# A change to a kernel

A Trainium2 kernel in Tile for eight cores. Each change is traced through the code before it is run; then its result is given, and at the end why.

## The inputs

From the reference program:

~~~python
kernel_name = 'mk_sandwich_d1_jaxref_r4_68d77b'
~~~

The reference program's inputs, by name, type and shape, before any split over the cores:

~~~text
L0_attn_x: bfloat16 [2, 4096, 256]
L0_attn_W_in: bfloat16 [256, 1024]
L0_attn_conv_w: bfloat16 [512, 1, 4]
L0_attn_conv_b: bfloat16 [512]
L0_attn_W_xproj: bfloat16 [512, 48]
L0_attn_W_dt: bfloat16 [16, 512]
L0_attn_b_dt: bfloat16 [512]
L0_attn_A_log: bfloat16 [512, 16]
L0_attn_D_skip: bfloat16 [512]
L0_attn_W_out: bfloat16 [512, 256]
L0_ffn_router: bfloat16 [256, 8]
L0_ffn_experts_gate: bfloat16 [8, 256, 128]
L0_ffn_experts_up: bfloat16 [8, 256, 128]
L0_ffn_experts_down: bfloat16 [8, 128, 256]
L0_ffn_shared_gate: bfloat16 [256, 256]
L0_ffn_shared_up: bfloat16 [256, 256]
L0_ffn_shared_down: bfloat16 [256, 256]
~~~

## The kernel

This version passes the check below. Parts that the changes do not touch are left out, as marked.

~~~python
import numpy as np
import concourse.bass as bass
import concourse.tile as tile
from concourse import mybir
from concourse.masks import make_identity
from concourse.expressions import smax
from collections import defaultdict
from contextlib import ExitStack
BF = mybir.dt.bfloat16
F32 = mybir.dt.float32
ALU = mybir.AluOpType
AF = mybir.ActivationFunctionType
NCH = 4
CH = 1024
TT = 128
EPS = 1e-5
EO = (0, 1, 2, 3, 8, 9, 4, 5, 6, 7)
DAB = 8
TOL = 0.3
DELTA = 0.15
COLS = 3500
WARM = 26
LAT = 0.12
ENG = mybir.EngineType
def input_shard_spec():
    q = ("core_b", "hbm")
    return {
        "L0_attn_W_dt": (None, q),
        "L0_attn_b_dt": (q,),
        "L0_attn_A_log": (q, None),
        "L0_attn_D_skip": (q,),
    }
class Vt:
    def __init__(self, mk, tag=None, bufs=0):
        self.mk, self.tag, self.bufs = mk, tag, bufs
        self.t = mk() if tag is None and mk is not None else None
        self.alloc = tag is None
        self.ops, self.writers = [], []
    def __getitem__(self, k):
        return self.t[k]
class Half:
    def __init__(self, v, b):
        self.v, self.b = v, b
    def __getitem__(self, k):
        return self.v.t[:, self.b][k]
class Op:
    pass
class Sched:
    def __init__(self):
        self.ops = []
    def __call__(self, eng, cost, fn, r=(), w=(), key=0.0, after=(), dma=0.0, lat=0.0):
        o = Op()
        o.alts = eng if isinstance(eng, dict) else {eng: cost}
        o.pen, o.prev = {}, None
        o.tset, o.settab, o.lock = None, None, 0
        o.crit, o.keepwarm, o.warm, o.cols = False, False, False, None
        o.fn, o.key, o.dma, o.lat, o.fin, o.users = fn, key, dma, lat, None, []
        r = [v.v if isinstance(v, Half) else v for v in r]
        w = [v.v if isinstance(v, Half) else v for v in w]
        o.vts = list(dict.fromkeys(r + w))
        deps = set(a for a in after if a is not None)
        for v in r:
            deps.update(v.writers)
# ... lines 64 to 71 left out
    def run(self):
# ... lines 73 to 77 left out
        for o in left:
            for d in o.deps:
                d.users.append(o)
            if o.prev is not None:
                o.nd += 1
                o.prev.users.append(o)
        ready = [o for o in left if o.nd == 0]
        nleft = len(left)
        def slot(o):
            t = 0.0
            for v in o.vts:
                if not v.alloc:
                    q = tags.setdefault(v.tag, [])
                    if len(q) >= v.bufs:
                        for u in q[len(q) - v.bufs].ops:
                            if u.fin is None:
                                return None
                            t = max(t, u.fin + LAT)
            return t
        pe, started, cur, lock = [], False, None, 0
        while nleft:
            best, cand, crit = {}, [], {}
            for o in ready:
                if o.tset is not None and o.tset != cur or o.settab and lock:
                    continue
                t = slot(o)
# ... lines 104 to 119 left out
            for e, st, o, c in cand:
                if not o.crit and st + c > crit.get(e, 1e9) + TOL:
                    continue
                sc = (o.key, st)
                if st <= emn[e] + DELTA and (e not in best or sc < best[e][0]):
                    best[e] = (sc, st, o, c)
            assert best, [(o.fn, o.key) for o in ready]
            e, (sc, st, o, c) = min(best.items(), key=lambda kv: kv[1][1])
            if o.keepwarm:
                started = True
            if o.settab:
                cur = o.settab
            lock += o.lock
            if o.warm and started:
# ... lines 134 to 136 left out
                for v in o.vts:
                    v.alloc = True
                continue
            for v in o.vts:
                if not v.alloc:
                    v.alloc = True
                    tags[v.tag].append(v)
                    v.t = v.mk()
            if e == "T":
# ... lines 146 to 151 left out
                else:
                    o.fn()
                pe.append((st + c, o.cols if o.cols is not None else c * 1950))
            elif len(o.alts) > 1:
                o.fn(e)
            else:
# ... lines 158 to 160 left out
            if o.dma:
                dmafree = max(dmafree, st + c + 1.2) + o.dma
                o.fin = dmafree + 0.6
            o.fin += o.lat + (.1 if e == "T" else 0)
            o.st = st
            ready.remove(o)
# ... lines 167 to 172 left out
def kernel(tc, ins, outs):
    nc = tc.nc
    V, G, S, T, Y = nc.vector, nc.gpsimd, nc.scalar, nc.tensor, nc.sync
# ... lines 176 to 180 left out
    xd = [nc.dram_tensor(f"xd{c}", [96, 2, 8, 64], BF) for c in range(NCH)]
    db = nc.dram_tensor("db", [128, 8, 1024], BF)
    od = [nc.dram_tensor(f"od{c}", [8, 128, 512], BF) for c in range(NCH)]
    with ExitStack() as es:
# ... lines 185 to 194 left out
        uz2 = [const.tile([128, 8, 256], BF, name=f"uzr{c}") for c in range(2)]
        dg2 = [const.tile([128, 8, 1024], BF, name=f"dgr{c}") for c in range(2)]
        uz_r = [uz2[c % 2] for c in range(NCH)]
        dg_r = [dg2[c % 2] for c in range(NCH)]
        yg_r = [const.tile([128, 8, TT], BF, name=f"ygr{c}") for c in range(NCH)]
        xt = [const.tile([128, 2, 256], BF, name=f"xt{c}") for c in range(NCH)]
        xh = const.tile([48, 256], BF, name="xh")
        hmask = const.tile([48, 1], F32, name="hmask")
        xv = x.rearrange("b (c g t) d -> c g t b d", c=NCH, g=2)
        ENGS = {"V": V, "G": G, "S": S}
        O = Sched()
        NS = 16 * NCH
        BB = (0, 1)
        FG = ((0, 512), (512, 512), (1024, 256))
        def C(mk):
            return Vt(mk)
        def W(shape, dt, name, bufs=2, pool=work, tag=None):
            tag = tag or name
            return Vt(lambda: pool.tile(shape, dt, name=name, tag=tag, bufs=bufs), (pool.name if hasattr(pool, "name") else id(pool), tag), bufs)
        def PG(shape, dt, name):
            return Vt(lambda: psg.tile(shape, dt, name=name, tag="g"), "psg", 2)
        def PD(shape, dt, name):
            return Vt(lambda: psd.tile(shape, dt, name=name, tag="dbu"), "psd", 2)
        def D(q, cost, dma, fn, r=(), w=(), key=0.0, after=()):
            return O(q, cost, fn, r, w, key, after, dma=dma)
        class Mark:
            def __init__(self):
                self.writers, self.ops, self.alloc = [], [], True
        XT = [Mark() for _ in range(NCH)]
        XH, HM = Mark(), Mark()
        def load_x(c, key):
            for g in range(2):
                D("Y", .4, .2, lambda g=g: Y.dma_start(out=xt[c][g * 64:(g + 1) * 64], in_=xv[c, g, bass.ds(pid * 64, 64)]), w=[XT[c]], key=key)
# ... lines 228 to 234 left out
        W_in_sb = C(lambda: work.tile([128, 2, 512], BF, name="W_in_sb", tag="dA", bufs=DAB))
        D("S", .1, .8, lambda: S.dma_start(out=W_in_sb[:], in_=ins["L0_attn_W_in"][:, 0:512].rearrange("(k p) c -> p k c", p=128)), w=[W_in_sb], key=-100)
        cw = C(lambda: work.tile([128, 512, 4], BF, name="cw", tag="dA", bufs=DAB))
        D("G", .5, 1.5, lambda: G.dma_start(out=cw[:], in_=ins["L0_attn_conv_w"].rearrange("c o k -> (o c k)").partition_broadcast(128)), w=[cw], key=-101)
        def ctile(shape, dt, name):
            return C(lambda: const.tile(shape, dt, name=name))
# ... lines 241 to 260 left out
        DBZ = Mark()
        def mkid():
            make_identity(nc, ident[:])
# ... lines 264 to 276 left out
        def load_late(after):
            D("Y", .6, .8, lambda: Y.dma_start(out=Wout[:], in_=ins["L0_attn_W_out"].rearrange("(j p) m -> p j m", p=128)), w=[Wout], key=-1, after=after)
            D("Y", .6, .1, lambda: Y.dma_start(out=Wr[:], in_=ins["L0_ffn_router"].rearrange("(k p) e -> p k e", p=128)), w=[Wr], key=-1, after=after)
            for w, (en, sn) in enumerate((("L0_ffn_experts_gate", "L0_ffn_shared_gate"), ("L0_ffn_experts_up", "L0_ffn_shared_up"))):
                for k in range(2):
                    D("Y", .6, .8, lambda w=w, k=k, en=en: Y.dma_start(out=Wgu[:, w, k, 0:1024].rearrange("p (e f) -> p e f", e=8),
                                                                       in_=ins[en][:, k * 128:(k + 1) * 128, :].rearrange("e p f -> p e f")), w=[Wgu], key=1.5, after=after)
                D("Y", .6, .4, lambda w=w, sn=sn: Y.dma_start(out=Wgu[:, w, :, 1024:1280], in_=ins[sn].rearrange("(k p) f -> p k f", p=128)), w=[Wgu], key=1.5, after=after)
            D("Y", .6, 1.5, lambda: Y.dma_start(out=Wd[:, 0:8, :], in_=ins["L0_ffn_experts_down"].rearrange("e p h -> p e h")), w=[Wd], key=2.5, after=after)
            D("Y", .6, .4, lambda: Y.dma_start(out=Wd[:, 8:10, :], in_=ins["L0_ffn_shared_down"].rearrange("(k p) h -> p k h", p=128)), w=[Wd], key=2.5, after=after)
# ... lines 287 to 294 left out
        O("V", .1, lambda: V.tensor_copy(cb32[:], cb16[:]), r=[cb16], w=[cb32], key=-68)
        for k0, s0 in ((0, 32), (32, 0), (64, 0)):
            O("V", .1, lambda k0=k0, s0=s0: V.tensor_copy(Wx96[:, :, k0:k0 + 16], Wx[:, :, s0:s0 + 16]), r=[Wx, Wx96], w=[Wx96], key=-60)
        O("V", .1, lambda: V.tensor_copy(bd32[:], bd16[:]), r=[bd16], w=[bd32], key=-30)
        O("V", .1, lambda: V.tensor_copy(ds32[:], ds16[:]), r=[ds16], w=[ds32], key=-29)
# ... lines 300 to 302 left out
        EXPSET, SILUSET, SPSET = "natural_log_exp_and_others", "silu_and_others", "softplus"
        def tab(name, key, after):
            o = O("S", 1.28, lambda: S.preload_act_table_set(name), key=key, after=after)
            o.settab = name
            return o
        def A(cost, fn, w, **kw):
            hold = w is not None and w != "any"
            o = O("S", cost, fn, after=list(kw.pop("after", ())) + ([expon.get(w)] if hold else []), w=kw.pop("wr", ()), **kw)
            o.tset = EXPSET
            if hold:
                win[w].append(o)
            return o
        def B(cost, fn, w, on, **kw):
            o = O("S", cost, fn, after=list(kw.pop("after", ())) + [on], w=kw.pop("wr", ()), **kw)
            blk[w].append(o)
            return o
        class LN:
            def __init__(self, name, key, w, p=128):
                self.st = W([128, 2, 6], F32, name + "st", tag="lnst", bufs=6)
                self.mv = W([128, 2, 2], F32, name + "mv", tag="lnmv", bufs=6)
                self.rs = W([128, 2, 1], F32, name + "rs", tag="lnrs", bufs=6)
                self.nb = W([128, 2, 1], F32, name + "nb", tag="lnnb", bufs=6)
                self.key, self.w, self.p = key, w, p
            def stats(self, i, src, dep):
                p = self.p
                def f():
                    V.bn_stats(self.st[:p, i, :], src())
                    V.bn_aggr(self.mv[:p, i, :], self.st[:p, i, :])
                O("V", .44, f, r=dep, w=[self.st, self.mv], key=self.key)
            def rstd(self, i0=0, i1=2, nb=True):
                p = self.p
                def f():
                    S.activation(self.rs[:p, i0:i1], self.mv[:p, i0:i1, 1:2], AF.Ln, bias=epst[:p, 0:1])
                    S.activation(self.rs[:p, i0:i1], self.rs[:p, i0:i1], AF.Exp, scale=-0.5)
                if self.w == "G":
                    def pv():
                        G.tensor_tensor(self.rs[:p, i0:i1], self.mv[:p, i0:i1, 1:2], mhalf[:p, i0:i1], ALU.pow)
# ... lines 340 to 342 left out
                    def pw():
                        G.tensor_scalar(self.rs[:p, i0:i1], self.mv[:p, i0:i1, 1:2], EPS, None, ALU.add)
                        G.tensor_tensor(self.rs[:p, i0:i1], self.rs[:p, i0:i1], mhalf[:p, i0:i1], ALU.pow)
# ... lines 346 to 348 left out
                    def g():
                        V.scalar_tensor_tensor(self.nb[:, i0:i1], self.mv[:, i0:i1, 0:1], -1.0, self.rs[:, i0:i1], ALU.mult, ALU.mult)
                    O("V", .08, g, r=[self.mv, self.rs], w=[self.nb], key=self.key + .2)
                return o
            def cent(self, i, dst, src, r, w):
                return O("V", .34, lambda: V.tensor_scalar(dst(), src(), self.mv[:self.p, i, 0:1], None, ALU.subtract), r=list(r) + [self.mv], w=w, key=self.key + .2)
            def scale_add(self, i, dst, src, add, r, w, after=()):
                return O("V", .34, lambda: V.scalar_tensor_tensor(dst(), src(), self.rs[:self.p, i, 0:1], add(), ALU.mult, ALU.add), r=list(r) + [self.rs], w=w,
                         key=self.key + .3, after=after)
            def apply(self, engs, i, dst, src, r, w, key=None):
                p = self.p
                def f(e=None):
                    e = e or next(iter(engs))
                    if e == "V":
                        V.tensor_scalar(dst(), src(), self.mv[:p, i, 0:1], self.rs[:p, i, 0:1], ALU.subtract, ALU.mult)
                    elif e == "S":
                        S.activation(dst(), src(), AF.Identity, scale=self.rs[:p, i, 0:1], bias=self.nb[:p, i, 0:1])
                    else:
                        G.tensor_scalar(dst(), src(), self.rs[:p, i, 0:1], self.nb[:p, i, 0:1], ALU.mult, ALU.add)
# ... lines 368 to 372 left out
        cc = es.enter_context(tc.collective(
            replica_groups=[list(range(8))],
            shared_outs=[t[:] for t in uz2] + [t[:] for t in dg2] + [t[:] for t in yg_r] + [t[:] for t in xd] + [t[:] for t in od],
            sems=5 * NCH + 2))
        def send(i, dst, src, **kw):
            return i, dst, cc.remote_dma_broadcast_einops(dst, src, remote_sem=cc.sems[i], **kw)
        def recv(tok, **kw):
            i, dst, inc = tok
            cc.wait_inc(cc.sems[i], inc, acquire=[dst], **kw)
        ST = [dict() for _ in range(NCH)]
        def F_ln(c, k, w):
            st = ST[c]
            l = LN("l1", k, w)
            xn = W([128, 2, 256], BF, "xn")
# ... lines 387 to 392 left out
            def trp():
                for kk in range(2):
                    for b in BB:
                        T.transpose(tp[:, kk, b, :], xn[:, b, kk * 128:(kk + 1) * 128], ident[:])
            O("T", .35, trp, r=[xn, ident], w=[tp], key=k + .4)
            xnT = st["xnT"] = W([128, 2, 2, 2, 67], BF, "xnT")
            O({"S": .62, "V": .62} if c < 2 else {"S": .62, }, 0, lambda e="S": (S.copy if e == "S" else V.tensor_copy)(xnT[:].rearrange("p k b g t -> p (k b g) t")[:, :, 3:67],
                                                            tp[:].rearrange("p k b (g t) -> p (k b g) t", g=2)), r=[tp], w=[xnT], key=k + .5)
            O("V", .15, lambda: V.tensor_copy(xnT[:].rearrange("p k b g t -> p (k b) g t")[:, :, :, 0:3],
                                              haloT[:].rearrange("p k (b c g i) -> p (k b) c g i", b=2, c=NCH, g=2)[:, :, c]), r=[haloT], w=[xnT], key=k + .6)
        def F_proj(c, k, w, on):
            st = ST[c]
            us = st["us"] = W([128, 8, 2, 128], BF, "us")
            U, Z = st["U"], st["Z"] = Mark(), Mark()
            xnT = st["xnT"]
            usv = lambda: us[:].rearrange("p (b j) w t -> p j w b t", b=2)
            for i in range(4):
                ww, jj = divmod(i, 2)
                kk = k + i * .3 + (.6 if i >= 2 else 0)
                ps = PG([128, 2, 2, 128], F32, "fps") if not (c == 0 and i < 2) else PD([128, 2, 2, 2, 128], F32, "fpd")
                pv = (lambda ps=ps: ps[:]) if not (c == 0 and i < 2) else (lambda ps=ps: ps[:, 0])
                def mm(pv=pv, ww=ww, jj=jj, j2=0, ns=()):
                    ps = pv()
                    j = jj * 2 + j2
                    if ww == 0:
                        for n in ns:
                            T.matmul(ps[:, j2], W4[:, n // 2, n % 2, j * 128:(j + 1) * 128],
                                     xnT[:, n % 2].rearrange("p b g t -> p (b g) t")[:, :, n // 2:n // 2 + 64],
                                     start=(n == 0), stop=(n == 7))
                    else:
                        for q in range(2):
                            T.matmul(ps[:, j2], Wz[:, q, j * 128:(j + 1) * 128],
                                     xnT[:, q].rearrange("p b g t -> p (b g) t")[:, :, 3:67], start=(q == 0), stop=(q == 1))
# ... lines 426 to 442 left out
        def F_x(c, k):
            st = ST[c]
            us, U = st["us"], st["U"]
            us_ = us
            xp = PG([96, 2, 128], F32, "xp")
            def mx():
                usv = us[:].rearrange("p (b j) w t -> p j w b t", b=2)
                for j in range(4):
                    T.matmul(xp[:], Wx96[:, j, :], usv[:, j, 0], start=(j == 0), stop=(j == 3))
# ... lines 452 to 454 left out
            def mb():
                for b in BB:
                    for j in range(4):
                        T.matmul(pb[:, b, :], us[:, b * 4 + j, 0, :], Wx[:, j, 16:32], start=(j == 0), stop=(j == 3))
            O("T", .25, mb, r=[U, Wx], w=[pb], key=k + .1).vts.append(us)
            us.ops.append(O.ops[-1])
            xo = W([96, 2, 128], BF, "xo", bufs=1)
            xs = st["xs"] = W([96, 2, 4, 128], BF, "xs", bufs=1)
            bs = W([128, 2, 4, 16], BF, "bs")
            O("S", .4, lambda: S.copy(xo[0:64], xp[0:64]), r=[xp], w=[xo], key=k + .1)
            O("V", .34, lambda: V.tensor_tensor(xo[64:96], xp[64:96], xo[32:64], ALU.subtract), r=[xp, xo], w=[xo], key=k + .3)
            O("V", .36, lambda: V.tensor_copy(xs[:], xo[:].unsqueeze(2).to_broadcast([96, 2, 4, 128])), r=[xo], w=[xs], key=k + .35)
            O("S", .3, lambda: S.copy(bs[:], pb[:].unsqueeze(2).to_broadcast([128, 2, 4, 16])), r=[pb], w=[bs], key=k + .2)
            DB = st["DB"] = Mark()
            prev = ST[c - 1]["sd"] if c else None
            DBH = st["DBH"] = [Mark(), Mark()]
            for nh in range(2):
                for g in range(2):
                    D("Y", .4, .25, lambda g=g, nh=nh: Y.dma_start(
                        out=bass.AP(db, g * 64 * 8192 + nh * 512, [[8192 + 8, 64], [1024, 8], [1, 8]]),
                        in_=bs[g * 64:g * 64 + 64, :, :, nh * 8:nh * 8 + 8].rearrange("p b q n -> p (b q) n")),
                      r=[bs, DBZ], w=[DB, DBH[nh]], key=k + .4 + .1 * nh, after=[prev])
        def F_send(c, k, gate, dgate=()):
            st = ST[c]
            XD, UZ, DG = st["XD"], st["UZ"], st["DG"] = Mark(), Mark(), [Mark(), Mark()]
            xs, us = st["xs"], st["us"]
            sx = D("G", .1, .6, lambda: recv(send(5 * c, xd[c][:], xs[:].rearrange("p b q (g t) -> p (b q) g t", g=2), rearrange="R p S g t -> S p g R t")),
              r=[xs], w=[XD], key=k, after=gate)
            sx.lat = 1.0
            dts = st["dts"] = W([48, CH], BF, "dts", bufs=1)
            D("Y", .4, .4, lambda: Y.dma_start(out=dts[:], in_=xd[c][32:80].rearrange("p g r t -> p (g r t)")), r=[XD], w=[dts], key=k + .05)
            D("G", .1, 1.5, lambda: recv(send(5 * c + 1, uz_r[c][:], us[:].rearrange("p s w t -> p s (w t)"), rearrange="R p S f -> S p R f")),
              r=[us, st["Z"]], w=[UZ], key=k + .1, after=list(gate) + [sx]).lat = 1.0
            da = list(gate)
            if c == 0:
                dchk = W([48, 1], BF, "dchk", bufs=1)
                da.append(O("G", .1, lambda: G.tensor_copy(dchk[:], dts[:, 0:1]), r=[dts], w=[dchk], key=k + .2))
            for nh in range(2):
                hs = slice(nh * 512, nh * 512 + 512)
                if c == 0:
                    da.append(st["sd"]) if nh else None
                    st["sd"] = D("G", .1, 2.95, lambda hs=hs, nh=nh: recv(send(21 if nh else 4, dg_r[c][:, :, hs], db[:, :, hs], rearrange="R p S f -> S p R f")),
                                 r=[st["DBH"][nh]], w=[DG[nh]], key=k + .3, after=list(da))
                    st["sd"].lat = .6
            if c:
                st["sd"] = D("G", .1, 5.9, lambda: recv(send(5 * c + 4, dg_r[c][:], db[:], rearrange="R p S f -> S p R f")),
                             r=[st["DB"], dts], w=DG, key=k + 1, after=da)
                st["sd"].lat = .6
        def D_sp(c, k, w, on):
            st = ST[c]
            dl = st["delta"] = W([128, CH], F32, "delta")
            v = W([128, 8, 128], BF, "v", bufs=1)
            for hf in range(2):
                sl = slice(hf * 512, hf * 512 + 512)
                dp = PG([128, 512], F32, "dp")
                O("T", .27, lambda dp=dp, sl=sl: T.matmul(dp[:], Wdt[:], st["dts"][:, sl], start=True, stop=True), r=[st["dts"], Wdt], w=[dp], key=k, after=[on])
                B(.62, lambda dp=dp, sl=sl: S.activation(dl[:, sl], dp[:], AF.Softplus, bias=bd32[:, 0:1]), w, on, r=[dp, bd32], wr=[dl], key=k + .1)
                O({"V": .62} if c == 0 else {"G": 1.1}, 0,
                  lambda e="V" if c == 0 else "G", sl=sl, hf=hf: ENGS[e].tensor_tensor(v[:, :, hf * 64:hf * 64 + 64], dl[:, sl].rearrange("p (r t) -> p r t", r=8),
                                                              uz_r[c][:, :, hf * 64:hf * 64 + 64], ALU.mult), r=[dl, st["UZ"]], w=[v], key=k + 1)
            vp = PG([128, 8, 128], BF, "vp")
            def tr():
                for r in range(8):
                    T.transpose(vp[:, r, :], v[:, r, :], ident[:])
            O("T", .53, tr, r=[v], w=[vp], key=k + 1.5)
            vT = st["vT"] = W([128, 8, 128], BF, "vT")
            O({"S": 1.05, "V": 1.1} if c == 0 else {"S": 1.05}, 0, lambda e="S": (S.copy if e == "S" else V.tensor_copy)(vT[:], vp[:]), r=[vp], w=[vT], key=k + 1.7)
        EXPO, CT, DA, DP, HP, HC, YA, HL = {}, {}, {}, {}, {}, {}, {}, {}
        HM_, CL, EX = {}, [None], [None]
        def E_chunk(c, n0, n1, w):
            dl = ST[c]["delta"]
            for n in range(n0, n1):
                dA = DA[16 * c + n] = W([128, CH], F32, "dA", bufs=DAB)
                A(1.06, lambda dA=dA, n=n: S.activation(dA[:], dl[:], AF.Exp, scale=Aneg[:, n:n + 1]), w, r=[dl, Aneg], wr=[dA], key=16 * c + n - 12)
                O.ops[-1].prev, EX[0] = EX[0], O.ops[-1]
        def S_chunk(c):
            st = ST[c]
            vT = st["vT"]
            yp = st["yp"] = Vt(lambda: psy.tile([128, 2, 512], F32, name="yp"), "yp", 1)
            hl = HL[c] = W([128, 16], BF, "hls")
            hm = HM_[c] = [Mark() for _ in range(8)]
            def dskip():
                for hf in BB:
                    T.matmul(yp[:, hf, :], Ddiag[:], uz_r[c][:, :, hf * 64:hf * 64 + 64], start=True, stop=False)
            YA = []
            ya = O("T", .53, dskip, r=[st["UZ"], Ddiag], w=[yp], key=16 * c + 1)
            for n in range(16):
                s = 16 * c + n
                if n % 2 == 0:
                    ct = CT[s // 2] = W([128, 2, CH], BF, "Cbc", bufs=3, pool=big)
                    if s == 0:
                        O("G", .1, lambda ct=ct: G.memset(ct[:, 0, 0:2], 0.0), w=[ct], key=-20, after=[ST[0]["sd"]])
                    cl = D("Y", .4, 1.6, lambda ct=ct, n=n: Y.dma_start(out=ct[:], in_=xd[c][n:n + 2].rearrange("n g r t -> n (g r t)").partition_broadcast(128)),
                      r=[st["XD"], ct], w=[ct], key=s - 3.5, after=[ST[0]["sd"]] if c == 0 else [])
                    cl.prev, CL[0] = CL[0], cl
                    h = HP[s // 2] = W([128, 2, CH], BF, "h", bufs=3, pool=big)
                dA = DA[s]
                dp = PD([128, 2, 512], F32, "dbu")
                def fill(nd=0, dp=dp, n=n):
                    for m in range(nd):
                        T.matmul(dp[:, 0, :], ident[:], zt[:, 0:512], start=True, stop=True)
                    dgv = dg_r[c][:].rearrange("p r (h t n) -> p r h n t", h=2, n=8)
                    for r in range(8):
                        for g in range(2):
                            T.matmul(dp[:, g, r * 64:r * 64 + 64], vT[g * 64:g * 64 + 64, r, :],
                                     dgv[g * 64:g * 64 + 64, r, n // 8, n % 8, :], start=True, stop=True)
                fo = O("T", .28, fill, r=[vT, st["DG"][n // 8]], w=[dp], key=s - 2)
                fo.crit, fo.keepwarm, fo.cols = True, True, 512
                hlp = HL.get(c - 1)
                O("V", 2.24, lambda h=h, dA=dA, dp=dp, n=n: V.tensor_tensor_scan(
                    h[:, n % 2, :], dA[:], dp[:].rearrange("p g f -> p (g f)"), 0.0 if c == 0 else hlp[:, n:n + 1], ALU.mult, ALU.add),
                  r=[dA, dp] + ([HM_[c - 1][n // 2]] if hlp else []), w=[h], key=s)
                if hlp:
                    O.ops[-1].vts.append(hlp)
                    hlp.ops.append(O.ops[-1])
                hc = W([128, CH], BF, "hc", bufs=3)
                if s == NS - 1:
                    for g in BB:
                        ho = O("V", .34, lambda g=g, hc=hc, h=h, ct=ct, n=n: V.tensor_tensor(hc[:, g * 512:(g + 1) * 512], h[:, n % 2, g * 512:(g + 1) * 512],
                                                                                      ct[:, n % 2, g * 512:(g + 1) * 512], ALU.mult), r=[h, ct], key=-100)
                        ho.vts.append(hc)
                        ya = O("T", .27, lambda g=g, hc=hc: T.matmul(yp[:, g, :], ident[:], hc[:, g * 512:(g + 1) * 512], start=False, stop=True), r=[], key=-100, after=[ya, ho])
                        ya.vts += [hc, yp]
                        YA.append(ya)
                    break
                O({"G": 2.1, "V": .62}, 0, lambda e, hc=hc, h=h, ct=ct, n=n: ENGS[e].tensor_tensor(hc[:], h[:, n % 2, :], ct[:, n % 2, :], ALU.mult),
                  r=[h, ct], w=[hc], key=s + .1 if s < NS - 2 else -100).pen = {"V": 0.0 if s >= NS - 2 else 5.0}
                if n % 2 and c < NCH - 1:
                    O("S", .12, lambda h=h, n=n: S.copy(hl[:, n - 1:n + 1], h[:, :, CH - 1]), r=[h], w=[hm[n // 2]], key=s - 30)
                    O.ops[-1].vts.append(hl)
                    hl.ops.append(O.ops[-1])
                def yacc(hc=hc, n=n):
                    for hf in BB:
                        T.matmul(yp[:, hf, :], ident[:], hc[:, hf * 512:(hf + 1) * 512], start=False, stop=(n == 15))
                ya = O("T", .53, yacc, r=[hc], w=[yp], key=s + 1 if s < NS - 3 else -100, after=[ya])
            yg = W([128, 8, 128], BF, "yg", bufs=1)
            k = 16 * c + 9 if c < NCH - 1 else -100
            for g in BB:
                O("V", .62, lambda g=g: V.tensor_tensor(yg[:, :, g * 64:g * 64 + 64], yp[:, g].rearrange("p (r t) -> p r t", r=8),
                                                   uz_r[c][:, :, 128 + g * 64:192 + g * 64], ALU.mult), r=[st["UZ"]] + ([] if YA else [yp]), w=[yg], key=k, after=YA[g:g + 1])
                if YA:
                    O.ops[-1].vts.append(yp)
            YS, YR = Mark(), Mark()
            st["YR"] = YR
            def sy():
                st["ytok"] = send(5 * c + 2, yg_r[c][:], yg[:], rearrange="R p S t -> S p R t")
            st["sy"] = D("G", .1, .75, sy, r=[yg], w=[YS], key=k + .1)
            st["sy"].lat = 1.5
            st["yw"] = O("G", .1, lambda: recv(st["ytok"], block_collective=c < NCH - 1), r=[YS], w=[YR], key=k + .2)
        def P_a(c, k, w):
            st = ST[c]
            tail = c == NCH - 1
            op = (PD if tail else PG)([128, 2, 256], F32, "op")
            def mo(b):
                for q in range(4):
                    T.matmul(op[:, b, :], yg_r[c][:, b * 4 + q, :], Wout[:, q, :], start=(q == 0), stop=(q == 3))
            if tail:
                x1 = st["x1"] = W([128, 2, 256], F32, "x1")
                xn2 = W([128, 2, 256], BF, "xn2", bufs=1)
                xc = W([128, 2, 256], F32, "xc", bufs=1)
                MO, X1, XN = ([Mark(), Mark()] for _ in range(3))
                st["XN"] = XN
                l2 = [LN("l2", k + b, w) for b in BB]
                l3 = [LN("l3", k + b + 2, w) for b in BB]
                for b in BB:
                    O("T", .53, lambda b=b: mo(b), r=[st["YR"], Wout], w=[MO[b]], key=k).vts.append(op)
                    op.ops.append(O.ops[-1])
                for b in BB:
                    l2[b].stats(b, lambda b=b: op[:, b, :], [MO[b]])
                    op.ops.append(O.ops[-1])
                    l2[b].rstd(b, b + 1, nb=False)
                    oc = l2[b].cent(b, lambda b=b: xc[:, b, :], lambda b=b: op[:, b, :], [MO[b]], [])
                    oc.vts.append(xc)
                    op.ops.append(oc)
                    oa = l2[b].scale_add(b, lambda b=b: x1[:, b, :], lambda b=b: xc[:, b, :], lambda b=b: xt[c][:, b, :], [XT[c]], [X1[b]], after=[oc])
                    oa.vts += [xc, x1]
                    x1.writers.append(oa)
                    l3[b].stats(b, lambda b=b: x1[:, b, :], [X1[b]])
                    st["l3r", b] = l3[b].rstd(b, b + 1, nb=False)
                    l3[b].apply({"V": .34}, b, lambda b=b: xn2[:, b, :], lambda b=b: x1[:, b, :], [X1[b]], [XN[b]]).vts.append(xn2)
                st["xn2"] = xn2
                return
            for b in BB:
                O("T", .53, lambda b=b: mo(b), r=[st["YR"], Wout], w=[op], key=k)
                O.ops[-1].tset, O.ops[-1].lock = EXPSET, 1
            l2 = LN("l2", k + .5, w)
            for b in BB:
                l2.stats(b, lambda b=b: op[:, b, :], [op])
            st["l2r"] = l2.rstd(nb=True)
            st["l2r"].lock = -2
            x1 = st["x1"] = W([128, 2, 256], F32, "x1")
            for b in BB:
                l2.apply({"S": .5}, b, lambda b=b: x1[:, b, :], lambda b=b: op[:, b, :], [op], [x1])
            for b in BB:
                O("G", .65, lambda b=b: G.tensor_tensor(x1[:, b, :], x1[:, b, :], xt[c][:, b, :], ALU.add), r=[x1, XT[c]], w=[x1], key=k + 1)
            l3 = LN("l3", k + 1.5, w)
            xn2 = W([128, 2, 256], BF, "xn2", bufs=1)
            for b in BB:
                l3.stats(b, lambda b=b: x1[:, b, :], [x1])
            l3.rstd(nb=True)
            for b in BB:
                l3.apply({"S": .5}, b, lambda b=b: xn2[:, b, :], lambda b=b: x1[:, b, :], [x1], [xn2])
            st["xn2"] = xn2
        def P_b(c, k, w):
            st = ST[c]
            xn2 = st["xn2"]
            tail = c == NCH - 1
            xT = st["xT"] = W([128, 2, 2, 128], BF, "xT", bufs=1)
            tp = PG([128, 2, 2, 128], BF, "tp2")
            for bs in ((0,), (1,)) if tail else (BB,):
                def tr(bs=bs):
                    for q in range(2):
                        for b in bs:
                            T.transpose(tp[:, q, b, :], xn2[:, b, q * 128:(q + 1) * 128], ident[:])
                tro = O("T", .17 * len(bs), tr, r=[st["XN"][bs[0]]] if tail else [xn2], w=[tp], key=k + 2)
                if tail:
                    tro.vts.append(xn2)
                    tpo = O("S" if bs[0] == 0 else "V", .41, lambda e=S.copy if bs[0] == 0 else V.tensor_copy, b=bs[0]: e(xT[:, :, b, :], tp[:, :, b, :]), w=[xT], key=k + 2.1, after=[tro])
                    tpo.vts.append(tp)
                    tp.ops.append(tpo)
                else:
                    O("S", .62, lambda: S.copy(xT[:], tp[:]), r=[tp], w=[xT], key=k + 2.1)
            lg = PG([128, 2, 8], F32, "lg")
            def ml():
                for b in BB:
                    for q in range(2):
                        T.matmul(lg[:, b, :], xT[:, q, b, :], Wr[:, q, :], start=(q == 0), stop=(q == 1))
            O("T", .25, ml, r=[xT, Wr], w=[lg], key=k + 2.2)
            m8, nm = W([128, 2, 8], F32, "m8"), W([128, 2], F32, "nm")
            lgs, ex, sm = W([128, 2, 8], F32, "lgs"), W([128, 2, 8], F32, "ex"), W([128, 2], F32, "sm")
            rc, co = W([128, 2], F32, "rc"), W([128, 2, 8], F32, "co")
            st["co"] = co
            def rt():
                V.tensor_copy(lgs[:], lg[:])
                for b in BB:
                    V.max(m8[:, b, :], lgs[:, b, :])
                if tail:
                    for b in BB:
                        V.tensor_scalar(sh[:, b, :], lgs[:, b, :], m8[:, b, 0:1], None, ALU.subtract)
                else:
                    V.tensor_scalar(nm[:].unsqueeze(2), m8[:, :, 0:1], -1.0, None, ALU.mult)
            if tail:
                sh = W([128, 2, 8], F32, "sh", bufs=1)
                O("V", .5, rt, r=[lg], w=[lgs, m8, sh], key=k + 2.3)
                O("G", .7, lambda: G.tensor_tensor(ex[:], efull[:], sh[:], ALU.pow), r=[efull, sh], w=[ex], key=k + 2.4)
                O("V", .1, lambda: V.tensor_reduce(sm[:], ex[:], mybir.AxisListType.X, ALU.add), r=[ex], w=[sm], key=k + 2.5)
            else:
                O("V", .4, rt, r=[lg], w=[lgs, m8, nm], key=k + 2.3)
            def rx():
                for b in BB:
                    S.activation(ex[:, b, :], lgs[:, b, :], AF.Exp, bias=nm[:, b:b + 1], accum_out=sm[:, b:b + 1])
            if not tail:
                st["rx"] = A(.6, rx, w, r=[lgs, nm], wr=[ex, sm], key=k + 2.4)
            def rco():
                V.reciprocal(rc[:], sm[:])
                for b in BB:
                    V.scalar_tensor_tensor(co[:, b, :], lgs[:, b, :], m8[:, b, 1:2], ex[:, b, :], ALU.is_ge, ALU.mult)
                for b in BB:
                    V.tensor_scalar(co[:, b, :], co[:, b, :], rc[:, b:b + 1], None, ALU.mult)
            O("V", .45, rco, r=[ex, sm, lgs, m8], w=[co, rc], key=k + 2.6)
        def P_gate(c, k, w, on):
            st = ST[c]
            xT = st["xT"]
            tail = c == NCH - 1
            for b in BB:
                st["sg", b] = W([128, 1280], BF, "sg")
            for fi in range(3):
                f0, fn = FG[fi]
                if tail:
                    gp = PD([128, 2, 512], F32, "gpt") if fi < 2 else PG([128, 2, 256], F32, "gpu")
                for b in BB:
                    if not tail:
                        gp = PG([128, 512], F32, "gp")
                    sg = st["sg", b]
                    gv = (lambda gp=gp, b=b, fn=fn: gp[:, b, 0:fn]) if tail else (lambda gp=gp, fn=fn: gp[:, 0:fn])
                    kk = k + .2 * (b * 3 + fi)
                    def mg(gv=gv, b=b, f0=f0, fn=fn):
                        for q in range(2):
                            T.matmul(gv(), xT[:, q, b, :], Wgu[:, 0, q, f0:f0 + fn], start=(q == 0), stop=(q == 1))
                    O("T", .53 * fn / 512, mg, r=[xT, Wgu], w=[gp], key=kk, after=[] if tail else [on])
                    B(.2 + .43 * fn / 512, lambda gv=gv, sg=sg, f0=f0, fn=fn: S.activation(sg[:, f0:f0 + fn], gv(), AF.Silu), w, on, r=[gp], wr=[sg], key=kk + .1)
        def P_up(c, k, kb=1.0):
            st = ST[c]
            tail = c == NCH - 1
            xT, co = st["xT"], st["co"]
            for b in BB:
                sg = st["sg", b]
                ups = []
                kk = k + b * kb
                for fi in range(3):
                    f0, fn = FG[fi]
                    if not tail:
                        up = PG([128, 512], F32, "up")
                    elif fi < 2:
                        if b == 0:
                            st["ut", fi] = PD([128, 2, 512], F32, "upt")
                        up = Half(st["ut", fi], b)
                    else:
                        if b == 0:
                            st["ut", fi] = PG([128, 2, 256], F32, "upu")
                        up = Half(st["ut", fi], b)
                    ups.append(up)
                    def mu(up=up, b=b, f0=f0, fn=fn):
                        for q in range(2):
                            T.matmul(up[:, 0:fn], xT[:, q, b, :], Wgu[:, 1, q, f0:f0 + fn], start=(q == 0), stop=(q == 1))
                    O("T", .53 * fn / 512, mu, r=[xT, Wgu, co, sg], w=[up], key=kk + .2 * fi)
                uc = W([128, 512], BF, "ffu", bufs=2)
                H = st["H", b] = [Mark(), Mark(), Mark()]
                def stt(sg=sg, up=ups[0], b=b, h=0):
                    for e in range(4 * h, 4 * h + 4):
                        V.scalar_tensor_tensor(sg[:, e * 128:(e + 1) * 128], sg[:, e * 128:(e + 1) * 128], co[:, b, e:e + 1],
                                               up[:, (e - 4 * h) * 128:(e - 4 * h + 1) * 128], ALU.mult, ALU.mult)
                def ucp(up=ups[1], b=b, uc=uc):
                    for e in range(4):
                        S.activation(uc[:, e * 128:(e + 1) * 128], up[:, e * 128:(e + 1) * 128], AF.Copy, scale=co[:, b, 4 + e:5 + e])
                O("V", 1.04, stt, r=[ups[0], sg, co], w=[H[0]], key=kk + .1)
                O("S", 1.6, ucp, r=[ups[1], co], w=[uc], key=kk + .3)
                O("V", .35, lambda sg=sg, uc=uc: V.tensor_tensor(sg[:, 512:1024], sg[:, 512:1024], uc[:], ALU.mult), r=[sg, uc], w=[H[1]], key=kk + .6)
                O("V", .35, lambda sg=sg, up=ups[2]: V.tensor_tensor(sg[:, 1024:1280], sg[:, 1024:1280], up[:, 0:256], ALU.mult), r=[sg, ups[2]], w=[H[2]], key=kk + .5)
        def P_dn(c, k, kb=1.0):
            st = ST[c]
            tail = c == NCH - 1
            ff = st["ff"] = W([128, 2, 256], F32, "ff", bufs=1)
            for b in BB:
                sg, H = st["sg", b], st["H", b]
                kk = k + b * kb
                hT = W([128, 10, 128], BF, "hT", bufs=2)
                hpt = PD([128, 10, 128], BF, "hpt") if tail else None
                for e0, e1 in ((0, 6), (6, 10)):
                    hp = hpt if tail else PG([128, 6, 128], BF, "hp")
                    o0 = 0 if tail else e0
                    def th(hp=hp, sg=sg, e0=e0, e1=e1, o0=o0):
                        for e in range(e0, e1):
                            T.transpose(hp[:, e - o0, :], sg[:, EO[e] * 128:(EO[e] + 1) * 128], ident[:])
                    tho = O("T", .067 * (e1 - e0), th, r=[sg] + ([H[0], H[2]] if e0 == 0 else [H[1]]), w=[hp], key=kk + .1 * (e0 != 0))
                    cp = O({"S": .2 + .106 * (e1 - e0), "V": .2 + .106 * (e1 - e0)} if tail else {"S": .2 + .106 * (e1 - e0)}, 0,
                           lambda e="S", hT=hT, hp=hp, e0=e0, e1=e1, o0=o0: (S.copy if e == "S" else V.tensor_copy)(hT[:, e0:e1, :], hp[:, e0 - o0:e1 - o0, :]),
                           r=[] if tail else [hp], w=[hT], key=kk + .2, after=[tho])
                    if tail:
                        cp.vts.append(hp)
                        hp.ops.append(cp)
                fo = PG([128, 256], F32, "fo")
                pm = []
                for e0 in (0, 5):
                    def dn(fo=fo, hT=hT, e0=e0):
                        for e in range(e0, e0 + 5):
                            T.matmul(fo[:], hT[:, e, :], Wd[:, EO[e], :], start=(e == 0), stop=(e == 9))
                    pm = [O("T", .67, dn, r=[hT, Wd], w=[fo], key=kk + .4, after=pm)]
                st["fo", b] = fo
                if not tail:
                    O("S", .4, lambda fo=fo, b=b: S.copy(ff[:, b, :], fo[:]), r=[fo], w=[ff], key=kk + .6)
        def P_fin(c, k, w):
            st = ST[c]
            tail = c == NCH - 1
            ff, x1 = st["ff"], st["x1"]
            l4 = LN("l4", k, w)
            src = (lambda b: st["fo", b][:]) if tail else (lambda b: ff[:, b, :])
            dep = (lambda b: st["fo", b]) if tail else (lambda b: ff)
            if not tail:
                for b in BB:
                    l4.stats(b, lambda b=b: src(b), [dep(b)])
                st["l4r"] = l4.rstd(nb=True)
            ob = W([128, 2, 256], BF, "ob")
            OD = Mark()
            for b in BB:
                if tail:
                    l4 = LN("l4", k + b, "G")
                    l4.stats(b, lambda b=b: src(b), [dep(b)])
                    l4.rstd(b, b + 1, nb=False)
                    oc = l4.cent(b, lambda b=b: ff[:, b, :], lambda b=b: src(b), [dep(b)], [])
                    oc.vts.append(ff)
                    oa = l4.scale_add(b, lambda b=b: ob[:, b, :], lambda b=b: ff[:, b, :], lambda b=b: x1[:, b, :], [x1], [], after=[oc])
                    oa.vts += [ff, ob]
                else:
                    oa = l4.apply({"S": .5}, b, lambda b=b: ff[:, b, :], lambda b=b: src(b), [dep(b)], [])
                    O("G", .65, lambda b=b: G.tensor_tensor(ob[:, b, :], ff[:, b, :], x1[:, b, :], ALU.add), r=[ff, x1], w=[ob], key=k + 1, after=[oa])
                if tail:
                    OD = Mark()
                    so = dg2[0][:, :, b * 256:(b + 1) * 256]
                    D("G", .1, 1.5, lambda b=b, so=so: recv(send(18 if b == 0 else 20, so, ob[:, b, :], repeat="R p f -> S p R f")), w=[OD], key=k + 2, after=[oa]).lat = 1
                    O.ops[-1].vts.append(ob)
                    for g in BB:
                        D("Y", .4, .8, lambda b=b, g=g, so=so: Y.dma_start(
                            out=out[b, c * CH + g * 512:c * CH + (g + 1) * 512, :].rearrange("(r t) d -> t r d", r=8),
                            in_=so[g * 64:g * 64 + 64]), r=[OD], key=k + 3)
            if not tail:
                D("G", .1, 2.9, lambda: recv(send(5 * c + 3, od[c][:], ob[:].rearrange("p b d -> p (b d)"), repeat="R p f -> S R p f")), r=[ob], w=[OD], key=k + 2,
                  after=[ST[NCH - 1]["sy"]] if c >= 1 else []).lat = 1
                for b in BB:
                    for g in range(2):
                        D("Y", .55, 1.6, lambda b=b, g=g: Y.dma_start(out=out[b, c * CH + g * 512:c * CH + (g + 1) * 512, :].rearrange("(r t) d -> r t d", r=8),
                                                                 in_=od[c][:, g * 64:g * 64 + 64, b * 256:(b + 1) * 256]), r=[OD], key=k + 3)
        for i in range(WARM):
            wt = PD([128, 2, 512], F32, "wt")
            def warm(wt=wt):
                for q in range(2):
                    T.matmul(wt[:, q, :], ident[:], zt[:, 0:512], start=True, stop=True)
            O("T", .86 if i < 5 else .52, warm, r=[ident, zt], w=[wt], key=-5).warm = True
        PW, PB = "p", "p"
        eon = tab(EXPSET, -110, [])
        expon[PW] = eon
        lh = LN("lh", -79, PW, p=48)
        lh.stats(0, lambda: xh[:, :], [XH])
        lh.rstd(0, 1, nb=False)
        O("V", .1, lambda: V.tensor_tensor(lh.rs[:48, 0], lh.rs[:48, 0], hmask[:, 0:1], ALU.mult), r=[lh.rs, HM], w=[lh.rs], key=-78.8)
        xnh = ctile([48, 256], BF, "xnh")
        lh.apply({"V": .3}, 0, lambda: xnh[:], lambda: xh[:], [XH], [xnh])
        hps = PG([128, 2, 48], BF, "hps")
        def trh():
            for k in range(2):
                T.transpose(hps[:, k, :], xnh[:, k * 128:(k + 1) * 128], ident[0:48, 0:48])
        O("T", .2, trh, r=[xnh, ident], w=[hps], key=-78.5)
        O("V", .2, lambda: V.tensor_copy(haloT[:], hps[:]), r=[hps], w=[haloT], key=-78.4)
        F_ln(0, -80, PW)
        F_ln(1, -60, None)
        A(.2, lambda: S.activation(Aneg[:], al16[:], AF.Exp), PW, r=[al16], wr=[Aneg], key=-45)
        O("V", .1, lambda: V.tensor_scalar(Aneg[:], Aneg[:], -1.0, None, ALU.mult), r=[Aneg], w=[Aneg], key=-10)
        siluon = tab(SILUSET, -66, list(win[PW]))
        F_proj(0, -65, PB, siluon)
        F_x(0, -64.3)
        F_send(0, -60, ())
        F_proj(1, -40, PB, siluon)
        spon = tab(SPSET, -36, list(blk[PB]))
        D_sp(0, -35, PB, spon)
        expon[0] = tab(EXPSET, -4, list(blk[PB]))
        F_x(1, -30)
        load_late([ST[0]["sd"]])
        load_x(2, 1.2)
        load_x(3, 1.3)
        for c in range(NCH):
            k0 = 16 * c
            E_chunk(c, 0, 16, "any")
            S_chunk(c)
            q0 = k0 - 8
            if c >= 1:
                P_a(c - 1, q0 - 14, "any")
            if c >= 2:
                P_up(c - 2, q0 - 2)
                P_dn(c - 2, q0)
                P_fin(c - 2, q0 + 4, "any")
            if c + 1 < NCH:
                F_send(c + 1, q0 + (5 if c else 0), [ST[c - 1]["yw"]] if c else [])
            if c + 2 < NCH:
                F_ln(c + 2, q0 + 3, "any")
            if c + 1 < NCH:
                sp = tab(SPSET, k0 + 12, ST[c + 1]["dts"].writers + (ST[c + 2]["xnT"].writers if c + 2 < NCH else []))
                D_sp(c + 1, q0 + 10, c, sp)
                if c + 2 < NCH:
                    sl = tab(SILUSET, q0 + 10, list(blk[c]))
                    F_proj(c + 2, q0 + 11, c, sl)
                expa = tab(EXPSET, q0, list(blk[c]))
                if c + 2 < NCH:
                    F_x(c + 2, q0 + 13)
            if c >= 1:
                P_b(c - 1, q0 - 14, "any")
                sl = tab(SILUSET, k0 + 12, [ST[c - 1]["rx"]] + ([expa] if c + 1 < NCH else []))
                P_gate(c - 1, q0 + 11.5, (c, "g"), sl)
                tab(EXPSET, q0, list(blk[c, "g"]))
        a, z = NCH - 2, NCH - 1
        k0 = NS
        P_up(a, k0 - 2)
        P_dn(a, k0)
        P_fin(a, k0 + 4, "any")
        P_a(z, -90, "any")
        sl = tab(SILUSET, k0 + 6, [ST[a]["l4r"], ST[z]["l3r", 0], ST[z]["l3r", 1]])
        P_b(z, -85, NCH)
        P_gate(z, -80, NCH, sl)
        P_up(z, -79)
        P_dn(z, -78)
        P_fin(z, -76, "any")
        O.run()
~~~

## The check

Each version is built for the chip and then run in the instruction-level simulator with its race detector on. The run must end, and the outputs must be finite and agree with the reference within bounds. A version can fail by a data race, a semaphore race, a deadlock, NaN or inf, wrong values, a read of memory that it has not written, or a refusal by the build. The simulator fills memory that was never written with NaN and refuses most reads of bytes that still belong to an earlier tile. Tile gives a tile its slot at its first write; tiles of one tag take their slots in the order in which the code first writes them, while other ready work may be reordered; a deadlock over slots is found when the kernel is built. The race detector takes semaphore waits and drains, with what follows from them, as order. Queue order serves between TensorE's matmuls and transposes, except in the row-tile case below; on another engine it does not order a compute instruction's write after an earlier compute instruction's read, whatever the distance. It also counts as data races, when nothing orders them, two engines on one PSUM bank and 32-partition quadrant, reads included; two matmuls from different row tiles of one tiling mode into one bank and quadrant; and two Pool instructions in which different Q7 cores both read or both write the same 16 partitions, the cores being counted from each operand's start partition. A wait on an engine's compute instruction covers its earlier compute instructions. Most reads of SBUF or PSUM bytes last written under another tensor's name are refused, padding included.

## Change 1, to the kernel above

~~~diff
--- before.py
+++ after.py
@@ -837,7 +837,16 @@
                         D("Y", .4, .8, lambda b=b, g=g, so=so: Y.dma_start(
                             out=out[b, c * CH + g * 512:c * CH + (g + 1) * 512, :].rearrange("(r t) d -> t r d", r=8),
                             in_=so[g * 64:g * 64 + 64]), r=[OD], key=k + 3)
-            if not tail:
+            if c in (NCH - 3, NCH - 2):
+                so = dg2[0][:, :, 512:1024] if c == NCH - 2 else dg2[1][:, :, 0:512]
+                D("G", .1, 3.0, lambda: recv(send(5 * c + 3, so, ob[:].rearrange("p b d -> p (b d)"), repeat="R p f -> S p R f")), r=[ob], w=[OD], key=k + 2,
+                  after=[ST[NCH - 1]["yw"]]).lat = 1
+                for b in BB:
+                    for g in BB:
+                        D("Y", .4, .8, lambda b=b, g=g: Y.dma_start(
+                            out=out[b, c * CH + g * 512:c * CH + (g + 1) * 512, :].rearrange("(r t) d -> t r d", r=8),
+                            in_=so[g * 64:g * 64 + 64, :, b * 256:(b + 1) * 256]), r=[OD], key=k + 3)
+            elif not tail:
                 D("G", .1, 2.9, lambda: recv(send(5 * c + 3, od[c][:], ob[:].rearrange("p b d -> p (b d)"), repeat="R p f -> S R p f")), r=[ob], w=[OD], key=k + 2,
                   after=[ST[NCH - 1]["sy"]] if c >= 1 else []).lat = 1
                 for b in BB:
@@ -913,8 +922,8 @@
         a, z = NCH - 2, NCH - 1
         k0 = NS
         P_up(a, k0 - 2)
-        P_dn(a, k0)
-        P_fin(a, k0 + 4, "any")
+        P_dn(a, -96)
+        P_fin(a, -95, "any")
         P_a(z, -90, "any")
         sl = tab(SILUSET, k0 + 6, [ST[a]["l4r"], ST[z]["l3r", 0], ST[z]["l3r", 1]])
         P_b(z, -85, NCH)
~~~

### Trace

1. The hunks, in order.
 - Hunk 1a: `P_fin` for c = 1 and c = 2 (`NCH - 3`, `NCH - 2`) no longer sends `ob` to DRAM `od[c]`. It sends to SBUF: `dg2[1][:, :, 0:512]` for c = 1 and `dg2[0][:, :, 512:1024]` for c = 2. Semaphores 8 and 13 are kept, and the pattern becomes `"R p f -> S p R f"`.
 - Hunk 1b: the gate of those sends moves from `ST[NCH - 1]["sy"]` to `ST[NCH - 1]["yw"]`.
 - Hunk 1c: four output DMAs per chunk read `so[g * 64:g * 64 + 64, :, b * 256:(b + 1) * 256]` and write `out` as `t r d`.
 - Hunk 1d: `elif not tail` is left with c = 0 only.
 - Hunk 2: the keys of `P_dn(2)` and `P_fin(2)` become -96 and -95.

2. Names. `P_fin(1)` is called in the trip c = 3 of the main loop, after `S_chunk(3)`, which sets `st["yw"]`. `P_fin(2)` comes after the loop. `P_fin(0)` runs in trip c = 2 and takes the `elif` with `after=[]`. `so` is assigned once per call in the new branch, so the late-bound lambdas see the right slice. No name fails.

3. Shapes. The source `ob[:].rearrange("p b d -> p (b d)")` is [128, 512] and the destination [128, 8, 512]. With R the rank, core R fills `[:, R, :]`. The tail uses the same pattern with [128, 256] into [128, 8, 256]. For output, `out[b, ...].rearrange("(r t) d -> t r d", r=8)` is [64, 8, 256], and the source is partitions g*64 to g*64+63, eight ranks, 256 columns. At c = 1, b = 1, g = 1, t = 5, r = 3, the row is 1024 + 512 + 3*64 + 5, from partition 69, rank 3, columns 256 to 511. The old `od[c]` path mapped `(r t)` in the same way. Values and element order close.

4. Operand rules. The output DMA reads SBUF with partitions in its first dim and a contiguous run of 256 bf16; the destination is DRAM. On the SBUF side the slice keeps partitions in dim 0, as the Trainium skill's DMA page requires. `dg2` is already in `shared_outs`. There is no new allocation and no space growth.

5. Semaphores. Indices 8 and 13 were used once each by the old sends and are still used once each. Tail 18 and 20, and 4, 9, 14, 19 and 21, are separate. `sems=5 * NCH + 2` gives 22, so the highest index is 21. Each send is paired with its own `recv`. Closed.

6. Does c = 2 overlap live data? `dg2[0]` belongs to chunks 0 and 2. The tail takes columns 0:256 and 256:512; c = 2 takes 512:1024, so they are disjoint. The last readers are the chunk 2 `fill` matmuls. The data in `ob` of chunk 2 comes through `yg_r[2]`, which is filled by every core's `yg` of chunk 2; every core's `yg` follows its sixteen scans, and those follow its fills. So the data path itself orders the send after all cores' reads, whatever the gate is. Closed by `T.matmul(op[:, b, :], yg_r[c][:, b * 4 + q, :], ...)`.

7. Does c = 1 overlap live data? `dg_r[3]` is `dg2[1]`. The fill uses `dgv = ...rearrange("p r (h t n) -> p r h n t", h=2, n=8)` with h = n // 8, so columns 0:512 are read by chunk 3's steps n = 0 to 7 (s = 48 to 55). The same columns are written by chunk 3's send on semaphore 19. The data in `ob` of chunk 1 passes only through `yg_r[1]`, which says nothing of chunk 3. Therefore the remote write into another core's `dg2[1]` needs an explicit order after that core's fills 48 to 55.

8. What gives that order? A local dependency on `dg2[1]` can at most cover the sender's own fills. Another core's fills are covered only by a received signal: its `yg` of chunk 3, sent by `sy` on semaphore 17 and waited for in `yw`. Hence the gate `after=[ST[NCH - 1]["yw"]]`. The old gate `sy` was enough, since `od[1]` had no earlier readers.

9. Does `yw` of chunk 3 hold back a later send? The line is `recv(st["ytok"], block_collective=c < NCH-1)`. For c = 0, 1, 2 the flag is True; for c = 3 it is False. The passing code gates remote overwrites of reused buffers with `F_send(c + 1, ..., [ST[c - 1]["yw"]] if c else [])`: in trip c = 1 the gate is `yw` of chunk 0, in trip c = 2 that of chunk 1. Each has the flag True. `yw` of chunk 3 gated no send before the change; its consumers were readers of `yg_r[3]`, which `acquire=[dst]` serves.

10. Is `after=` alone enough? It goes to `Sched`, which decides the order in which the Python calls are made. It gives the instructions no dependency of their own. The `yw` wait acquires `yg_r[3]`; the send for c = 1 reads `ob` and writes `dg2[1]`. They share no tensor, so no tensor dependency joins them. The flag that would make the wait block collectives is False on this wait. The internals of `wait_inc` are not printed; the name of the flag and its pairing with each earlier gate are the evidence.

11. A trip by hand. `ob` of chunk 1 is ready well before the end, since its `P_dn` and `P_fin` keys are near 40 to 46. On core 0, chunk 3's fills to s = 55 and its scans finish, and `sy` goes out. The send on semaphore 8 then has its source and its local destination free. If it leaves without the received count on 17, it writes `dg2[1][:, 0, 0:512]` on core 5, say, while core 5's PE may still read those columns at s = 52. No wait on core 0 then covers core 5's PE. That is a data race on SBUF, with wrong values a possible follow-up.

12. Could another wait supply the order? The tail receives on 18 and 20 come later. The chunk 3 receive on 19 shows that the `dg` of all cores has arrived, not that it has been read. The waits on 7 and 12 (`yw` of chunks 1 and 2) show only that earlier chunks are finished. None covers fills 48 to 55 on a remote core.

13. Slots. `ob` has two buffers by the default of `W`; chunk 1's slot is now held until its send after `yw(3)`. Chunk 3's `ob` comes after `yw(3)` by its data, so there is no cycle. `ff` with one buffer is freed by adds before the send. In `P_dn(2)` each `hp` is consumed into `hT` before `fo` is first written, so raised priority makes no chain that holds one PSUM slot while needing another. `l4r` still precedes the SILU load. No deadlock is seen; part of `run` is left out.

14. Output reads. The four `Y` DMAs read after `OD`, and `acquire=[dst]` covers the slice they read. No unwritten read is seen, as all eight ranks write their slots.

15. Weighing. Shapes, semaphores, slots and the c = 2 destination close. The c = 1 destination is the exposed access: it relies wholly on a wait that carries `block_collective=False`. The forecast is a data race between the remote write into `dg2[1][:, :, 0:512]` and another core's chunk 3 fills. The doubt is whether the wait's place on the Pool queue orders the send all the same.

Verdict before the run: it fails with a data race (chance of passing: 37 in 100).

### Result

The version failed with a data race.

~~~text
concourse.bass_interp.WorkerRaceCondition: Worker process crashed during simulation: 1 (exit code 1), 2 (exit code 1), 3 (exit code 1), 4 (exit code 1), 6 (exit code 1), 7 (exit code 1), 8 (exit code 1)
Worker 1 raised bass_rust.RaceCondition: Multi-core race on dgr1_119: prior op issued by core 0, current op issued by core 6 (detected on core 0)
WRITE(dgr1_119) without proper synchronization with prior op READ(dgr1_119) which is core 0 PE instruction #2712, but this WRITE is only synchronized with core 0 PE instructions through #2686.
Prior Instruction I-2482 :  PE Matmult out=[dt.float32@dbu_2469_set+384:[[1024, 128], [1, 64]]] in=[dt.bfloat16@dgr1_119_set+6146:[[8192, 64], [8, 64]], dt.bfloat16@vT_2404_set+768:[[1024, 64], [1, 128]]] start_tensor_calc=True stop_tensor_calc=True tile_size=(64, 128) tile_position=(0, 0) ldweights=False  layer=timed_kernel
Current Instruction I-3152 :  PL RemoteDMABroadcastHostgenTriggerAnt wait:S[Pool_88]>=87 out=[dt.bfloat16@dgr1_119_set:[[8192, 128], [1024, 8], [1, 512]]] in=[dt.bfloat16@ob_3093_set:[[512, 128], [1, 512]]] contiguous_bytes=1024 remote_sem=109 remote_sem_name=collective_8_88 local_sem_update=SyncUpdate(sync_type='semaphore', id=146, ant_name='DMAHOSTGEN3_88', update_mode='sem-add-imm', update_value=16, update_reg=None) src_stride_d=0 src_stride_i=262144 src_stride_j=0 dst_stride_s=2048 dst_stride_i=262144 dst_stride_j=0 dim_i=128 dim_j=1 dst_shared=False cce=0 cce_dtype=0 replica_group_size=8  [cut]
Prior Instruction Traceback:
File "kernel.py", line 934, in kernel
O.run()
File "kernel.py", line 151, in run
o.fn(nd)
File "kernel.py", line 559, in fill
T.matmul(dp[:, g, r * 64:r * 64 + 64], vT[g * 64:g * 64 + 64, r, :],
~~~

## Trying a fix

Step 10 found it: core 6's send on `collective_8_88` overwrites `dgr1` without being ordered after core 0's matmul #2712, which reads it; it is ordered only through #2686. Offset 6146 is rank 6, n = 2, step 50. The wait of `yw` for chunk 3 must block the collective. The message is cut after `replica_group_size`.

~~~diff
--- before.py
+++ after.py
@@ -601,5 +601,5 @@
             st["sy"] = D("G", .1, .75, sy, r=[yg], w=[YS], key=k + .1)
             st["sy"].lat = 1.5
-            st["yw"] = O("G", .1, lambda: recv(st["ytok"], block_collective=c < NCH - 1), r=[YS], w=[YR], key=k + .2)
+            st["yw"] = O("G", .1, lambda: recv(st["ytok"], block_collective=True), r=[YS], w=[YR], key=k + .2)
         def P_a(c, k, w):
             st = ST[c]
~~~

With the flag True, Pool waits for all eight cores' chunk 3 `yg` before the sends on semaphores 8 and 13. Each `yg` follows its core's last `yp` matmul and so fills 48 to 55. The new risk is a Pool stall forming a cycle, but every core issues `sy` before this wait. Slots and semaphore totals stay as they were. A fault in the new output reads, hidden so far, is the remaining doubt. Chance of passing: 90 in 100.

The patched version passed the check.

The pass confirms that the blocking wait closes the race, and that the repaired version builds and its outputs agree with the reference; the patched version was not run on a chip. The patch cures the fault and keeps every part of the change. It gives up the freedom of Pool work queued behind the wait, and of chunk 2's send, which step 6 shows was already ordered by its data, to go before all chunk 3 `yg` have arrived.

## Why change 1 failed

The rule that decides the case comes from the tool's semantics of `wait_inc`: without `block_collective=True` a receive on `cc.sems` executes nothing on Pool; later accesses to its `acquire=` buffers wait, here `yg_r[3]`, which the send for c = 1 neither reads nor writes. The gate `after=` shapes only the order in which `Sched` makes the calls. Before the change the send went to `od[1]`, which no earlier instruction reads.

On a chip the missing order is just as real, but neither message nor code shows a read overtaken, so on this evidence only the checker objects.

The trace in hindsight. The forecast was right. Steps 7 to 11 decided it, and they hold. Step 10 rested partly on the flag's name and left the internals of `wait_inc` open; the result and the repair bear out its reading. The doubt in step 15, "whether the wait's place on the Pool queue orders the send all the same", closes: a declared wait has no place on that queue. Step 13 leaned on left-out parts of `run`; the patched version's pass shows no deadlock over slots.

To carry over. When a push is moved onto a buffer that peers still read, check that the receive meant to gate it either holds later sends (`block_collective=True`) or acquires a buffer on which the push depends, directly or through its data, as chunk 2's send does in step 6. A place in `after=` behind a declared wait, by itself, orders nothing on another core.
